# A change to a kernel

A Trainium2 kernel in Tile for eight cores. Each change is traced through the code before it is run; then its result is given, and at the end why.

## The reference

~~~python
import numpy as np
import jax
import jax.numpy as jnp
def _softmax(x, axis=-1):
    return jax.nn.softmax(x, axis=axis)
def _gelu(x):
    return jax.nn.gelu(x, approximate=True)
def _silu(x):
    return jax.nn.silu(x)
def _sigmoid(x):
    return jax.nn.sigmoid(x)
def _layernorm(x, axis=-1, eps=1e-05):
    m = jnp.mean(x, axis=axis, keepdims=True)
    v = jnp.var(x, axis=axis, keepdims=True)
    return (x - m) / jnp.sqrt(v + eps)
def _scatter_add(tgt, idx, src, axis=0):
    return tgt.at[idx].add(src)
def _segment_sum(src, seg, n):
    return jax.ops.segment_sum(src, seg, n)
kernel_name = 'mk_xattn_ffn_d1_seqx_r8_43a415'
def setup_float32(seed: int=0):
    np.random.seed(seed)
    _w = jnp.asarray
    def _rec_inputs():
        import jax
        import jax.numpy as jnp
        _rk = jax.random.key(0)
        x = -0.0002928 + 1 * jax.random.normal(jax.random.fold_in(_rk, 1), (128, 64, 128), jnp.float32)
        _lenS = 64 - jax.random.randint(jax.random.fold_in(_rk, 7), (128,), 0, max(1, 64 // 4) + 1, jnp.int32)
        _lenS2 = 64 - jax.random.randint(jax.random.fold_in(_rk, 8), (128,), 0, max(1, 64 // 4) + 1, jnp.int32)
        _ctx_1024P = jax.random.normal(jax.random.fold_in(_rk, 11), (128, 16, 128), jnp.float32)
        _ctx_1024c = jax.random.dirichlet(jax.random.fold_in(_rk, 511), 0.3 * jnp.ones((16,), jnp.float32), (128, 64))
        _ctx_1024t = jnp.einsum('bsk,bkd->bsd', _ctx_1024c, _ctx_1024P)
        _ctx_1024t = _ctx_1024t * jax.lax.rsqrt(jnp.mean(jnp.square(_ctx_1024t)) + 1e-12) * 0.953939
        ctx_1024 = -1.39393e-06 + 0.999914 * (_ctx_1024t + 0.3 * jax.random.normal(jax.random.fold_in(_rk, 611), (128, 64, 128), jnp.float32))
        return (x, ctx_1024)
    x, ctx_1024 = _rec_inputs()
    def _L0_xattn_setup():
        import jax, jax.numpy as jnp
        import numpy as np
        D_MODEL = 128
        NUM_HEADS = 16
        D_K = D_MODEL // NUM_HEADS
        def _split_heads(x, B, S):
            return x.reshape(B, S, NUM_HEADS, D_K).transpose(0, 2, 1, 3)
        key = jax.random.key(0)
        ks = jax.random.split(key, 12)
        B, S, D = (2, 256, D_MODEL)
        s = 1.0 / np.sqrt(D)
        inp = {'Q': jax.random.normal(ks[0], (B, S, D), jnp.float32), 'K': jax.random.normal(ks[1], (B, S, D), jnp.float32), 'V': jax.random.normal(ks[2], (B, S, D), jnp.float32), 'Wq': jax.random.normal(ks[3], (D, D), jnp.float32) * s, 'bq': jax.random.normal(ks[4], (D,), jnp.float32) * s, 'Wk': jax.random.normal(ks[5], (D, D), jnp.float32) * s, 'bk': jax.random.normal(ks[6], (D,), jnp.float32) * s, 'Wv': jax.random.normal(ks[7], (D, D), jnp.float32) * s, 'bv': jax.random.normal(ks[8], (D,), jnp.float32) * s, 'Wo': jax.random.normal(ks[9], (D, D), jnp.float32) * s, 'bo': jax.random.normal(ks[10], (D,), jnp.float32) * s}
        return inp
    _L0_xattn_all = _L0_xattn_setup()
    _L0_xattn_in = {k: v for k, v in _L0_xattn_all.items() if k in ('Wq', 'bq', 'Wk', 'bk', 'Wv', 'bv', 'Wo', 'bo')}
    del _L0_xattn_all
    def _L0_ffn_setup():
        import jax, jax.numpy as jnp
        import numpy as np
        D_MODEL, D_FF, N_EXP = (128, 512, 8)
        key = jax.random.key(0)
        ks = jax.random.split(key, 8)
        s = lambda fan_in: 1.0 / np.sqrt(fan_in)
        x = jax.random.normal(ks[0], (4, 256, D_MODEL), dtype=jnp.float32)
        Wr = jax.random.uniform(ks[1], (N_EXP, D_MODEL), jnp.float32, -s(D_MODEL), s(D_MODEL))
        br = jax.random.uniform(ks[2], (N_EXP,), jnp.float32, -s(D_MODEL), s(D_MODEL))
        W1 = jax.random.uniform(ks[3], (N_EXP, D_FF, D_MODEL), jnp.float32, -s(D_MODEL), s(D_MODEL))
        b1 = jax.random.uniform(ks[4], (N_EXP, D_FF), jnp.float32, -s(D_MODEL), s(D_MODEL))
        W2 = jax.random.uniform(ks[5], (N_EXP, D_MODEL, D_FF), jnp.float32, -s(D_FF), s(D_FF))
        b2 = jax.random.uniform(ks[6], (N_EXP, D_MODEL), jnp.float32, -s(D_FF), s(D_FF))
        return {'x': x, 'Wr': Wr, 'br': br, 'W1': W1, 'b1': b1, 'W2': W2, 'b2': b2}
    _L0_ffn_all = _L0_ffn_setup()
    _L0_ffn_in = {k: v for k, v in _L0_ffn_all.items() if k in ('Wr', 'br', 'W1', 'b1', 'W2', 'b2')}
    del _L0_ffn_all
    return {'x': x, 'ctx_1024': ctx_1024, 'L0_xattn_Wq': _L0_xattn_in['Wq'], 'L0_xattn_bq': _L0_xattn_in['bq'], 'L0_xattn_Wk': _L0_xattn_in['Wk'], 'L0_xattn_bk': _L0_xattn_in['bk'], 'L0_xattn_Wv': _L0_xattn_in['Wv'], 'L0_xattn_bv': _L0_xattn_in['bv'], 'L0_xattn_Wo': _L0_xattn_in['Wo'], 'L0_xattn_bo': _L0_xattn_in['bo'], 'L0_ffn_Wr': _L0_ffn_in['Wr'], 'L0_ffn_br': _L0_ffn_in['br'], 'L0_ffn_W1': _L0_ffn_in['W1'], 'L0_ffn_b1': _L0_ffn_in['b1'], 'L0_ffn_W2': _L0_ffn_in['W2'], 'L0_ffn_b2': _L0_ffn_in['b2']}
def reference_float32(x, ctx_1024, L0_xattn_Wq, L0_xattn_bq, L0_xattn_Wk, L0_xattn_bk, L0_xattn_Wv, L0_xattn_bv, L0_xattn_Wo, L0_xattn_bo, L0_ffn_Wr, L0_ffn_br, L0_ffn_W1, L0_ffn_b1, L0_ffn_W2, L0_ffn_b2):
    import jax
    import jax.numpy as jnp
    def _L0_xattn_ref(Q, K, V, Wq, bq, Wk, bk, Wv, bv, Wo, bo):
        import jax, jax.numpy as jnp
        import numpy as np
        D_MODEL = 128
        NUM_HEADS = 16
        D_K = D_MODEL // NUM_HEADS
        def _split_heads(x, B, S):
            return x.reshape(B, S, NUM_HEADS, D_K).transpose(0, 2, 1, 3)
        B, S, D = Q.shape
        q = _split_heads(Q @ Wq.T + bq, B, S)
        k = _split_heads(K @ Wk.T + bk, B, S)
        v = _split_heads(V @ Wv.T + bv, B, S)
        scale = 1.0 / np.sqrt(D_K).astype(np.float32)
        scores = jnp.einsum('bhqd,bhkd->bhqk', q, k) * scale
        probs = jax.nn.softmax(scores, axis=-1)
        out = jnp.einsum('bhqk,bhkd->bhqd', probs, v)
        out = out.transpose(0, 2, 1, 3).reshape(B, S, D)
        return out @ Wo.T + bo
    def _L0_ffn_ref(x, Wr, br, W1, b1, W2, b2):
        import jax, jax.numpy as jnp
        import numpy as np
        D_MODEL, D_FF, N_EXP = (128, 512, 8)
        B, S, D = x.shape
        xf = x.reshape(-1, D)
        logits = xf @ Wr.T + br
        expert_idx = jnp.argmax(logits, axis=-1)
        h = jax.nn.relu(jnp.einsum('td,efd->etf', xf, W1) + b1[:, None, :])
        y = jnp.einsum('etf,edf->etd', h, W2) + b2[:, None, :]
        out = y[expert_idx, jnp.arange(xf.shape[0])]
        return out.reshape(B, S, D)
    x = x + _L0_xattn_ref(_layernorm(x, axis=-1), ctx_1024, ctx_1024, L0_xattn_Wq, L0_xattn_bq, L0_xattn_Wk, L0_xattn_bk, L0_xattn_Wv, L0_xattn_bv, L0_xattn_Wo, L0_xattn_bo)
    x = x + _L0_ffn_ref(_layernorm(x, axis=-1), L0_ffn_Wr, L0_ffn_br, L0_ffn_W1, L0_ffn_b1, L0_ffn_W2, L0_ffn_b2)
    return x
_drawn_inputs = setup_float32
def setup_float32(seed=0):
    import zlib
    import numpy as np
    out = dict(_drawn_inputs(seed))
    spreads = {}
    factors = {'L0_xattn_bk': 8.0, 'L0_ffn_b1': 3.258}
    for name, (base, spread) in spreads.items():
        noise = np.random.default_rng([zlib.crc32(name.encode()), seed]).standard_normal(out[name].shape)
        drawn = base * np.exp(spread * noise) if base else spread * noise
        out[name] = jnp.asarray(drawn.astype(out[name].dtype))
    for name, factor in factors.items():
        out[name] = (out[name] * factor).astype(out[name].dtype)
    return out
def setup_inputs():
    return {k: jnp.asarray(v).astype(jnp.bfloat16) for k, v in setup_float32(0).items()}
def reference(**inputs):
    out = reference_float32(**{k: v.astype(jnp.float32) for k, v in inputs.items()})
    return jax.tree.map(lambda v: v.astype(jnp.bfloat16), out)
~~~

## The kernel

This version passes the check below. Lines that stand in the diff are not repeated here, as marked.

~~~python
from contextlib import ExitStack
from concourse import bass, mybir
from concourse.masks import make_identity
BF = mybir.dt.bfloat16
F16 = mybir.dt.float16
F32 = mybir.dt.float32
I32 = mybir.dt.int32
ALU = mybir.AluOpType
ACTF = mybir.ActivationFunctionType
AX = mybir.AxisListType
R8 = ("core_a", "core_b", "hbm")
SHIFT = 0.0625
SCALE = float(8 ** -0.5)
NORM_LIMIT = 224.0
FORCE_SLOW = False
def input_shard_spec():
    return {
        "x": (R8, None, None),
        "ctx_1024": (R8, None, None),
        "L0_ffn_W1": (R8, None, None),
        "L0_ffn_b1": (R8, None),
        "L0_ffn_W2": (R8, None, None),
    }
def kernel(tc, ins, outs):
    nc = tc.nc
    V, S, G, P = nc.vector, nc.scalar, nc.gpsimd, nc.tensor
    groups = [list(range(8))]
# ... lines 28 to 38 stand in the diff
            hold = ExitStack()
            for i in insts:
                hold.enter_context(tc.issue_after(i.ins))
            return hold
        S.preload_act_table_set("natural_log_exp_and_others")
        X = const.tile([128, 2, 4, 128], BF, name="X")
        C = const.tile([128, 2, 4, 128], BF, name="C")
        xv = ins["x"][:, :, :].rearrange("b s d -> (b s) d").rearrange("(g b p s) d -> g p b (s d)", g=2, b=2, s=2)
        cv = ins["ctx_1024"][:, :, :].rearrange("b s d -> (b s) d").rearrange("(g b p s) d -> g p b (s d)", g=2, b=2, s=2)
        Wn = const.tile([128, 4, 128], BF, name="Wn")
        W1n = const.tile([128, 4, 128], BF, name="W1n")
        W2n = const.tile([128, 512], BF, name="W2n")
        Wrn = const.tile([8, 128], BF, name="Wrn")
        bq_h = const.tile([128, 1], BF, name="bq_h")
        bv_r = const.tile([128, 128], BF, name="bv_r")
        bo_r = const.tile([128, 128], BF, name="bo_r")
        br_r = const.tile([128, 8], BF, name="br_r")
        b1_r = const.tile([128, 512], BF, name="b1_r")
        b2_r = const.tile([128, 1024], BF, name="b2_r")
        def pair(t, g):
            return t[:, g].rearrange("p (b s) d -> p b (s d)", b=2)
        def every_row(ap, n):
            return ap.unsqueeze(0).to_broadcast([128, n])
        nc.sync.dma_start(out=pair(X, 0), in_=xv[0])
        nc.scalar.dma_start(out=Wn[:, 1], in_=ins["L0_xattn_Wk"][:, :])
        nc.sync.dma_start(out=pair(C, 0), in_=cv[0])
        nc.scalar.dma_start(out=Wn[:, 0], in_=ins["L0_xattn_Wq"][:, :])
        nc.sync.dma_start(out=Wn[:, 2], in_=ins["L0_xattn_Wv"][:, :])
        nc.sync.dma_start(out=bq_h[:], in_=ins["L0_xattn_bq"][:].unsqueeze(1))
        nc.sync.dma_start(out=pair(C, 1), in_=cv[1])
        nc.sync.dma_start(out=pair(X, 1), in_=xv[1])
        nc.sync.dma_start(out=bv_r[:], in_=every_row(ins["L0_xattn_bv"][:], 128))
        nc.sync.dma_start(out=W1n[:], in_=ins["L0_ffn_W1"][0].rearrange("(b f) d -> f b d", f=128))
        nc.sync.dma_start(out=b1_r[:], in_=ins["L0_ffn_b1"][0:1, :].to_broadcast([128, 512]))
        nc.sync.dma_start(out=W2n[:], in_=ins["L0_ffn_W2"][0])
        nc.sync.dma_start(out=Wn[:, 3], in_=ins["L0_xattn_Wo"][:, :])
        nc.sync.dma_start(out=bo_r[:], in_=every_row(ins["L0_xattn_bo"][:], 128))
        nc.sync.dma_start(out=Wrn[:], in_=ins["L0_ffn_Wr"][:, :])
        nc.sync.dma_start(out=br_r[:], in_=every_row(ins["L0_ffn_br"][:], 8))
        nc.sync.dma_start(out=b2_r[:], in_=every_row(ins["L0_ffn_b2"][:, :].rearrange("e d -> (e d)"), 1024))
        ident = const.tile([128, 128], BF, name="ident")
        make_identity(nc, ident[:])
        eps = const.tile([128, 1], F32, name="eps")
        G.memset(eps[:], 1e-5)
        m16 = const.tile([128, 16], F32, name="m16")
        G.memset(m16[:], 1.0)
        G.affine_select(out=m16[:], in_=m16[:], pattern=[[-8, 16]], compare_op=ALU.is_ge, fill=0.0, base=0, channel_multiplier=1)
        G.affine_select(out=m16[:], in_=m16[:], pattern=[[8, 16]], compare_op=ALU.is_ge, fill=0.0, base=7, channel_multiplier=-1)
        m8 = const.tile([128, 8], F32, name="m8")
        G.tensor_tensor(out=m8[:], in0=m16[:, 0:8], in1=m16[:, 8:16], op=ALU.add)
        bq_c = const.tile([128, 1], F32, name="bq_c")
        G.tensor_copy(out=bq_c[:], in_=bq_h[:])
        VaM = const.tile([128, 2, 2112], BF, name="VaM")
        G.memset(VaM[:, 0].bitcast(F32), 0.0)
        hm = const.tile([128, 576], BF, name="hm")
        V.memset(hm[:].bitcast(F32), 0.0)
        def diag(t, b, n):
            a = 8 + 16 * b
            return t[64 * b:64 * b + 64, a:a + 32 * n].rearrange("p (h x) -> p h x", x=32)[:, :, 0:8]
        def window(t, h):
            a = 32 * h + 8 - 8 * (h % 2)
            return t[:, a:a + 32]
        for b in range(2):
            V.memset(diag(hm, b, 16), 1.0)
        ones = const.tile([128, 128], BF, name="ones")
        G.memset(ones[:], 1.0)
        cap = const.tile([128, 128], BF, name="cap")
        G.memset(cap[:], NORM_LIMIT / 128.0)
        tri = const.tile([128, 128], BF, name="tri")
# ... lines 108 to 113 stand in the diff
        e128 = const.tile([128, 8], F32, name="e128")
        G.iota(e128[:], pattern=[[128, 8]], base=0, channel_multiplier=0, allow_small_or_imprecise_dtypes=True)
        e128h = const.tile([128, 8], BF, name="e128h")
        G.tensor_copy(out=e128h[:], in_=e128[:])
        d8 = const.tile([128, 8], F32, name="d8")
        G.iota(d8[:], pattern=[[-1, 8]], base=8, channel_multiplier=0, allow_small_or_imprecise_dtypes=True)
        iota = const.tile([128, 1024], F16, name="iota")
        G.iota(iota[:], pattern=[[1, 1024]], base=0, channel_multiplier=0, allow_small_or_imprecise_dtypes=True)
        pcol = const.tile([128, 8], F32, name="pcol")
        G.iota(pcol[:], pattern=[[128, 8]], base=0, channel_multiplier=1, allow_small_or_imprecise_dtypes=True)
        idf16 = const.tile([128, 128], F16, name="idf16")
        G.tensor_copy(out=idf16[:], in_=ident[:])
        idf32 = const.tile([128, 128], F32, name="idf32")
        G.tensor_copy(out=idf32[:], in_=ident[:])
        m16b = const.tile([128, 16], BF, name="m16b")
        G.tensor_copy(out=m16b[:], in_=m16[:])
        wst = const.tile([4, 2], F32, name="wst")
        G.memset(wst[:], 1.0)
        G.affine_select(out=wst[:, 0:1], in_=wst[:, 0:1], pattern=[[0, 1]], compare_op=ALU.is_ge, fill=0.0, base=1, channel_multiplier=-1)
        G.affine_select(out=wst[:, 1:2], in_=wst[:, 1:2], pattern=[[0, 1]], compare_op=ALU.is_ge, fill=0.0, base=-2, channel_multiplier=1)
        QT = const.tile([128, 2, 512], BF, name="QT")
        QM = const.tile([128, 2, 8, 512], BF, name="QM")
        KT = const.tile([128, 2, 512], BF, name="KT")
        OT = const.tile([128, 2, 2, 256], BF, name="OT")
        WT = const.tile([128, 3, 128], BF, name="WT")
        WoZ = const.tile([128, 4, 128], BF, name="WoZ")
        WrT = const.tile([128, 8], BF, name="WrT")
        Wmine = const.tile([128, 1024], BF, name="Wmine")
        Wall = const.tile([128, 8, 1024], BF, name="Wall")
        smax = const.tile([128, 2, 4], F32, name="smax")
        G.memset(smax[:], 0.0)
        def rstd_of(mv, name):
            r = work.tile([128, 4], F32, name=name)
# ... lines 147 to 160 stand in the diff
            for j in range(4):
                V.bn_stats(out=st6[:, j], in_=src(j))
            for j in range(4):
                V.bn_aggr(out=mv[:, j], in_=st6[:, j])
            return mv
        def weights_a():
            pw = pg(BF)
            for i in (1, 0, 2):
# ... lines 169 to 175 stand in the diff
            return ap.rearrange("d (w x p) -> d w x p", x=4, w=4)
        def kproj_a(g):
# ... lines 178 to 190 stand in the diff
            for w in range(4):
                P.matmul(out=pv[:, w * 128:(w + 1) * 128], lhsT=cT[:, w * 128:(w + 1) * 128], rhs=WT[:, 2], start=False, stop=(w == 3))
            for b in range(2):
                (V.tensor_copy if b else S.copy)(out=diag(VaM[:, g], b, 64), in_=pv[64 * b:64 * b + 64].rearrange("p (h d) -> p h d", d=8))
        def qproj_a(g):
            mv = stats_of(lambda j: X[:, g, j], "mv1")
            r, last = rstd_of(mv, "r1")
            return mv, r, last
        def qproj_b(g, mv, r):
            xn = work.tile([128, 4, 128], BF, name="xn")
            for j in range(4):
                V.tensor_scalar(out=xn[:, j], in0=X[:, g, j], scalar1=mv[:, j, 0:1], scalar2=r[:, j:j + 1], op0=ALU.subtract, op1=ALU.mult)
            px = pg(BF)
# ... lines 204 to 213 stand in the diff
                    last["G"] = G.tensor_scalar(out=QM[:, g, s], in0=QT[:, g], scalar1=m8[:, s:s + 1], scalar2=1.0, op0=ALU.mult, op1=ALU.mult)
                elif s == 4:
                    last["S"] = S.mul(out=QM[:, g, s], in_=QT[:, g], mul=m8[:, s:s + 1])
                else:
                    last["V"] = V.tensor_scalar(out=QM[:, g, s], in0=QT[:, g], scalar1=m8[:, s:s + 1], scalar2=None, op0=ALU.mult)
            return list(last.values())
        sqs = {}
        def guard_squares(g):
            sq = work.tile([128, 2, 512], BF, name="sq")
            G.tensor_tensor(out=sq[:, 0], in0=QT[:, g], in1=QT[:, g], op=ALU.mult)
            G.tensor_tensor(out=sq[:, 1], in0=KT[:, g], in1=KT[:, g], op=ALU.mult)
            sqs[g] = sq
        def guard_stats(g):
            sq = sqs[g]
            pn = pg(F32, 128)
            for a in range(2):
                for j in range(4):
                    P.matmul(out=pn[:, (a * 4 + j) * 16:(a * 4 + j + 1) * 16], lhsT=sq[:, a, j * 128:(j + 1) * 128], rhs=m16b[:], start=True, stop=True)
            V.tensor_reduce(out=smax[:, g, 0:2], in_=pn[:].rearrange("p (a b) -> p a b", a=2), axis=AX.X, op=ALU.max)
        def attn(g, slow=False):
            if slow:
                for s in range(8):
# ... lines 236 to 263 stand in the diff
                    pt = pg(BF, 1024)
                    bs = slice(64 * b, 64 * b + 64)
                    for h in range(16):
                        P.transpose(out=pt[bs, h * 64:(h + 1) * 64], in_=En[bs, h], identity=ident[bs, bs])
                    V.tensor_copy(out=E[bs].rearrange("p h q -> p (h q)"), in_=pt[bs])
            pend = [scores(0), scores(1)]
            yield
            for w in range(4):
                probs(w, pend.pop(0))
                if w < 2:
                    pend.append(scores(w + 2))
                for x in range(2):
                    for h2 in range(2):
                        for c in range(4):
                            h = 8 * x + 2 * c + h2
                            P.matmul(out=pav[x][32 * c:32 * c + 32, w * 64:(w + 1) * 64], lhsT=window(VaM[:, g, w * 512:], h), rhs=Es[:, w, h], start=(w == 0 and h2 == 0), stop=False)
                if w % 2:
                    u = w // 2
                    for x in range(2):
                        for h2 in range(2):
                            for c in range(4):
                                h = 8 * x + 2 * c + h2
                                P.matmul(out=pav[x][32 * c:32 * c + 32, 256 + u * 128:256 + (u + 1) * 128].rearrange("p (r q) -> p r q", r=2), lhsT=window(hm[:], h), rhs=Es[:, 2 * u:2 * u + 2, h], start=False, stop=(u == 1 and h2 == 1))
                yield
            for x in range(2):
                rec = work.tile([128, 256], F32, name="rec")
                S.activation(out=rec[:], in_=pav[x][:, 256:512], func=ACTF.Ln)
                S.activation(out=rec[:], in_=rec[:], func=ACTF.Exp, scale=-1.0)
                V.tensor_tensor(
                    out=OT[:, g, x].rearrange("d (s w p) -> d w s p", s=2, w=4),
                    in0=pav[x][:, 0:256].rearrange("d (w s p) -> d w s p", s=2, w=4),
# ... lines 295 to 315 stand in the diff
            pl = pg(F32, 32)
            pl3 = pl[:].rearrange("p (j e) -> p j e", j=4)
            P.matmul(out=pl3, lhsT=ident[:], rhs=br_r[:].unsqueeze(1).to_broadcast([128, 4, 8]), start=True, stop=False)
            for j in range(4):
                P.matmul(out=pl3[:, j], lhsT=xT[:, j * 128:(j + 1) * 128], rhs=WrT[:], start=False, stop=(j == 3))
            mx = work.tile([128, 4], F32, name="mx")
            V.tensor_reduce(out=mx[:], in_=pl3, axis=AX.X, op=ALU.max)
            w = work.tile([128, 4, 8], F32, name="w")
            V.tensor_tensor(out=w[:], in0=pl3, in1=mx[:].unsqueeze(2).to_broadcast([128, 4, 8]), op=ALU.is_equal)
            V.tensor_tensor(out=w[:], in0=w[:], in1=d8[:].unsqueeze(1).to_broadcast([128, 4, 8]), op=ALU.mult)
            V.tensor_reduce(out=mx[:], in_=w[:], axis=AX.X, op=ALU.max)
            oh = work.tile([128, 4, 8], BF, name="oh")
            V.tensor_tensor(out=oh[:], in0=w[:], in1=mx[:].unsqueeze(2).to_broadcast([128, 4, 8]), op=ALU.is_equal)
            pr = pg(F32, 40)
            pr3 = pr[:, 0:32].rearrange("p (j e) -> p j e", j=4)
            P.matmul(out=pr3, lhsT=ident[:], rhs=e128h[:].unsqueeze(1).to_broadcast([128, 4, 8]), start=True, stop=False)
            P.matmul(out=pr3, lhsT=tri[:], rhs=oh[:], start=False, stop=False)
            for s in range(1, 4):
                P.matmul(out=pr3[:, s:], lhsT=ones[:], rhs=oh[:, 0:4 - s], start=False, stop=False)
            for j in range(4):
                P.matmul(out=pr[:, 32:40], lhsT=cap[:], rhs=oh[:, j], start=False, stop=(j == 3))
            pos = pick(oh, pr3, "pos")
            return xn, oh, pos, pr
        def pick(oh, vals, name):
            t = work.tile([128, 4, 8], F32, name=name + "t")
            V.tensor_tensor(out=t[:], in0=vals, in1=oh[:], op=ALU.mult)
            o = work.tile([128, 4], F32, name=name)
            V.tensor_reduce(out=o[:], in_=t[:], axis=AX.X, op=ALU.add)
            return o
        def matrices(pos, pool_share):
            ph = work.tile([128, 4], F16, name="ph")
            V.tensor_copy(out=ph[:], in_=pos[:])
            Pm = work.tile([128, 4, 1024], BF, name="Pm", bufs=2)
            for j in range(4):
                V.tensor_scalar(out=Pm[:, j], in0=iota[:], scalar1=pos[:, j:j + 1], scalar2=None, op0=ALU.is_equal)
            pp = pg()
            for j in range(4):
                P.matmul(out=pp[:, j * 128:(j + 1) * 128], lhsT=ph[:, j:j + 1].to_broadcast([128, 128]), rhs=idf16[:], start=True, stop=True)
            prow = work.tile([128, 512], F16, name="prow")
            S.copy(out=prow[:], in_=pp[:])
            PT = work.tile([128, 8, 512], BF, name="PT", bufs=2)
            for e in range(8):
                if e in pool_share:
                    G.tensor_scalar(out=PT[:, e], in0=prow[:], scalar1=pcol[:, e:e + 1], scalar2=None, op0=ALU.is_equal)
# ... lines 360 to 366 stand in the diff
            pw = pg(BF)
            for k in range(4):
                P.transpose(out=pw[:, k * 128:(k + 1) * 128], in_=WoP[:, k], identity=ident[:])
            V.tensor_copy(out=WoZ[:].rearrange("p a b -> p (a b)"), in_=pw[:])
# ... lines 371 to 386 stand in the diff
                P.transpose(out=p2[:, f * 128:(f + 1) * 128], in_=W2n[:, f * 128:(f + 1) * 128], identity=ident[:])
            V.tensor_copy(out=Wmine[:, 512:1024], in_=p2[:])
            gather(Wall, Wmine)
        def gather(dst, src):
            with tc.collective(replica_groups=groups, shared_outs=[dst[:]], sems=1) as cc:
                (recv,) = cc.sems
                inc = cc.remote_dma_broadcast_einops(dst[:], src[:], remote_sem=recv, repeat="R p f -> S p R f")
                cc.wait_inc(recv, inc, acquire=[dst[:]])
# ... lines 395 to 455 stand in the diff
        def slow_group(g):
# ... lines 457 to 466 stand in the diff
                a = work.tile([128, 4], F32, name="ap")
                b = work.tile([128, 4], F32, name="bp")
                V.tensor_scalar(out=t[:], in0=rank[:], scalar1=-128.0 * p, scalar2=None, op0=ALU.add)
                V.tensor_scalar(out=a[:], in0=t[:], scalar1=0.0, scalar2=None, op0=ALU.is_ge)
                V.tensor_scalar(out=b[:], in0=t[:], scalar1=128.0, scalar2=None, op0=ALU.is_lt)
                V.tensor_tensor(out=a[:], in0=a[:], in1=b[:], op=ALU.mult)
                V.tensor_tensor(out=t[:], in0=t[:], in1=esel[:], op=ALU.add)
                V.tensor_scalar(out=t[:], in0=t[:], scalar1=1.0, scalar2=None, op0=ALU.add)
                V.tensor_tensor(out=t[:], in0=t[:], in1=a[:], op=ALU.mult)
                V.tensor_scalar(out=t[:], in0=t[:], scalar1=-1.0, scalar2=None, op0=ALU.add)
                Pm, PT = matrices(t, ())
                experts(xn, Pm, PT, pyu, p == 3)
            emit(g, 0, pyu)
            emit(g, 1, pyu)
        allst = const.tile([128, 8, 8], F32, name="allst")
        flag = const.tile([1, 1], I32, name="flag")
        def make_flag():
            gather(allst, smax[:].rearrange("p a b -> p (a b)"))
            m = work.tile([128, 8], F32, name="fm")
            V.tensor_reduce(out=m[:], in_=allst[:].rearrange("p r c -> p c r"), axis=AX.X, op=ALU.max)
            m4 = work.tile([128, 4], F32, name="fm4")
            V.tensor_tensor(out=m4[:], in0=m[:, 0:4], in1=m[:, 4:8], op=ALU.max)
            pf = pg(F32, 130)
            P.transpose(out=pf[0:4, 0:128], in_=m4[:], identity=idf32[:])
            m1 = work.tile([4, 1], F32, name="fm1")
            V.tensor_reduce(out=m1[:], in_=pf[0:4, 0:128], axis=AX.X, op=ALU.max)
            pf2 = pf[:, 128:130]
            P.matmul(out=pf2[0:1, :], lhsT=m1[:], rhs=wst[:], start=True, stop=True)
            m0 = work.tile([1, 1], F32, name="fm0")
            V.tensor_reduce(out=m0[:], in_=pf2[0:1, :], axis=AX.X, op=ALU.max)
            V.tensor_scalar(out=flag[:], in0=m0[:], scalar1=-1.0 if FORCE_SLOW else NORM_LIMIT, scalar2=None, op0=ALU.is_gt)
        def heavy(g):
            rt = route(g)
            V.tensor_reduce(out=smax[:, g, 2:3], in_=rt[3][:, 32:40], axis=AX.X, op=ALU.max)
# ... lines 501 to 529 stand in the diff
            guard_stats(0)
            guard_stats(1)
            x1, m1 = heavy(1)
            moe(0, x0, *m0)
            make_flag()
            moe(1, x1, *m1)
        fl = nc.values_load(flag[0:1, 0:1], min_val=0, max_val=1)
        with tc.If(fl != 0):
            slow_group(0)
            slow_group(1)
~~~

## The check

Each version is built for the chip and then run in the instruction-level simulator with its race detector on. The run must end, and the outputs must be finite and agree with the reference within bounds. A version can fail by a data race, a semaphore race, a deadlock, NaN or inf, wrong values, a read of memory that it has not written, or a refusal by the build. The simulator fills memory that was never written with NaN and refuses most reads of bytes that still belong to an earlier tile. Tile gives a tile its slot at its first write; tiles of one tag take their slots in the order in which the code first writes them, while other ready work may be reordered; a deadlock over slots is found when the kernel is built. The race detector takes semaphore waits and drains, with what follows from them, as order. Queue order serves between TensorE's matmuls and transposes, except in the row-tile case below; on another engine it does not order a compute instruction's write after an earlier compute instruction's read, whatever the distance. It also counts as data races, when nothing orders them, two engines on one PSUM bank and 32-partition quadrant, reads included; two matmuls from different row tiles of one tiling mode into one bank and quadrant; and two Pool instructions in which different Q7 cores both read or both write the same 16 partitions, the cores being counted from each operand's start partition. A wait on an engine's compute instruction covers its earlier compute instructions. Most reads of SBUF or PSUM bytes last written under another tensor's name are refused, padding included.

## Change 1, to the kernel above

~~~diff
--- before.py
+++ after.py
@@ -28,11 +28,13 @@
     with ExitStack() as st:
         const = st.enter_context(tc.tile_pool(name="const", bufs=1))
         work = st.enter_context(tc.tile_pool(name="work", bufs=2))
-        ps_s = st.enter_context(tc.tile_pool(name="ps_s", bufs=2, space=bass.MemoryType.PSUM))
+        ps_s = st.enter_context(tc.tile_pool(name="ps_s", bufs=4, space=bass.MemoryType.PSUM))
         ps_a = st.enter_context(tc.tile_pool(name="ps_a", bufs=2, space=bass.MemoryType.PSUM))
         ps_g = st.enter_context(tc.tile_pool(name="ps_g", bufs=2, space=bass.MemoryType.PSUM))
         def pg(dt=F32, n=512):
             return ps_g.tile([128, n], dt, name="pg", tag="pg")
+        def ps1():
+            return ps_s.tile([128, 512], F32, name="ps", tag="ps")
         def pa(dt=F32, n=512):
             return ps_a.tile([128, n], dt, name="pa", tag="pa")
         def after(*insts):
@@ -108,6 +110,8 @@
         G.affine_select(out=tri[:], in_=ones[:], pattern=[[1, 128]], compare_op=ALU.is_ge, fill=0.0, base=-1, channel_multiplier=-1)
         ident8 = const.tile([128, 128], BF, name="ident8")
         G.tensor_scalar(out=ident8[:], in0=ident[:], scalar1=1.0 / (128.0 * SHIFT), scalar2=None, op0=ALU.mult)
+        cen = const.tile([128, 128], BF, name="cen")
+        G.tensor_scalar(out=cen[:], in0=ident[:], scalar1=-1.0 / 128.0, scalar2=None, op0=ALU.add)
         WoP = const.tile([128, 4, 128], BF, name="WoP")
         G.memset(WoP[:].bitcast(F32), 0.0)
         G.memset(VaM[:, 1].bitcast(F32), 0.0)
@@ -147,14 +151,6 @@
             S.activation(out=r[:], in_=mv[:, :, 1], func=ACTF.Ln, bias=eps[:])
             last = S.activation(out=r[:], in_=r[:], func=ACTF.Exp, scale=-0.5)
             return r, last
-        def normalize(src, mv, r, dst):
-            sh = work.tile([128, 4], F32, name="sh")
-            V.scalar_tensor_tensor(out=sh[:], in0=mv[:, :, 0], scalar=-1.0, in1=r[:], op0=ALU.mult, op1=ALU.mult)
-            for j in (2, 0, 3, 1):
-                if j >= 2:
-                    S.activation(out=dst[:, j], in_=src(j), func=ACTF.Identity, scale=r[:, j:j + 1], bias=sh[:, j:j + 1])
-                else:
-                    V.tensor_scalar(out=dst[:, j], in0=src(j), scalar1=mv[:, j, 0:1], scalar2=r[:, j:j + 1], op0=ALU.subtract, op1=ALU.mult)
         def stats_of(src, name):
             st6 = work.tile([128, 4, 6], F32, name=name + "6")
             mv = work.tile([128, 4, 2], F32, name=name)
@@ -169,7 +165,7 @@
                 P.transpose(out=pw[:, i * 128:(i + 1) * 128], in_=Wn[:, i], identity=ident[:])
             return pw
         def weights_a2(pw):
-            S.copy(out=WT[:].rearrange("p a b -> p (a b)"), in_=pw[:, 0:384])
+            V.tensor_copy(out=WT[:].rearrange("p a b -> p (a b)"), in_=pw[:, 0:384])
         def perm(ap):
             return ap.rearrange("d (x w p) -> d w x p", x=4, w=4)
         def split(ap):
@@ -178,13 +174,15 @@
             pc = pg(BF)
             for j in range(4):
                 P.transpose(out=pc[:, j * 128:(j + 1) * 128], in_=C[:, g, j], identity=ident[:])
+            return pc
+        def kproj_c(g, pc):
             cT = work.tile([128, 512], BF, name="cT")
             (V.tensor_copy if g else S.copy)(out=split(cT[:]), in_=perm(pc[:]))
             return cT
         def kproj_b(g, cT):
             pk = pg()
             P.matmul(out=pk[:], lhsT=WT[:, 1], rhs=cT[:], start=True, stop=True)
-            S.copy(out=KT[:, g], in_=pk[:])
+            (V.tensor_copy if g else S.copy)(out=KT[:, g], in_=pk[:])
         def vproj(g, cT):
             pv = pg()
             P.matmul(out=pv[:].rearrange("p (a b) -> p a b", a=4), lhsT=ident[:], rhs=bv_r[:].unsqueeze(1).to_broadcast([128, 4, 128]), start=True, stop=False)
@@ -204,10 +202,14 @@
             for j in range(4):
                 P.transpose(out=px[:, j * 128:(j + 1) * 128], in_=xn[:, j], identity=ident[:])
             xT = work.tile([128, 512], BF, name="xT")
-            V.tensor_copy(out=split(xT[:]), in_=perm(px[:]))
+            xcopy = V.tensor_copy(out=split(xT[:]), in_=perm(px[:]))
+            return xT, xcopy
+        def qproj_c(g, xT):
             pq = pg()
             P.matmul(out=pq[:], lhsT=WT[:, 0], rhs=xT[:], start=True, stop=True)
-            S.activation(out=QT[:, g], in_=pq[:], func=ACTF.Identity, bias=bq_c[:])
+            qcopy = S.activation(out=QT[:, g], in_=pq[:], func=ACTF.Identity, bias=bq_c[:])
+            return qcopy
+        def qmask(g):
             last = {}
             for s in range(8):
                 if s in (2, 6):
@@ -236,28 +238,29 @@
                     V.tensor_scalar(out=QM[:, g, s], in0=KT[:, g], scalar1=m8[:, s:s + 1], scalar2=None, op0=ALU.mult)
             kv = KT[:, g].rearrange("d (i k) -> d i k", i=8)
             qn = QT[:, g].rearrange("d (i k) -> d i k", i=8)
-            qv = QM[:, g].rearrange("d s (i q) -> d i s q", i=8)
+            qv = QM[:, g].rearrange("d s (i q) -> d s i q", i=8)
             pav = [pa(), pa()]
             Es = work.tile([128, 4, 16, 64], BF, name="E", bufs=2)
             def scores(w):
-                ps = ps_s.tile([128, 2, 512], F32, name="ps", tag="ps")
+                ps = [ps1(), ps1()]
                 for b in range(2):
-                    i = 2 * w + b
                     for hf in range(2):
                         rs = slice(64 * hf, 64 * hf + 64)
-                        P.matmul(out=ps[64 * b:64 * b + 64, hf], lhsT=(qn if slow else kv)[rs, i], rhs=qv[rs, i], start=True, stop=True)
+                        P.matmul(out=ps[hf][64 * b:64 * b + 64], lhsT=(qn if slow else kv)[rs, 2 * w + b], rhs=qv[rs, :, 2 * w + b], start=True, stop=True)
                 return ps
             def probs(w, ps):
                 E = Es[:, w]
-                psf = ps[:].rearrange("p a b -> p (a b)")
                 if not slow:
-                    S.activation(out=E.rearrange("p h q -> p (h q)"), in_=psf, func=ACTF.Exp, scale=SCALE)
+                    for hf in range(2):
+                        S.activation(out=E[:, 8 * hf:8 * hf + 8].rearrange("p h q -> p (h q)"), in_=ps[hf][:], func=ACTF.Exp, scale=SCALE)
                     return
-                ps3 = ps[:].rearrange("p a (s k) -> p (a s) k", k=64)
                 mx = work.tile([128, 16], F32, name="smx")
-                V.tensor_reduce(out=mx[:], in_=ps3, axis=AX.X, op=ALU.max)
                 D = work.tile([128, 16, 64], F32, name="D", bufs=1)
-                V.tensor_tensor(out=D[:], in0=ps3, in1=mx[:].unsqueeze(2).to_broadcast([128, 16, 64]), op=ALU.subtract)
+                for hf in range(2):
+                    hs = slice(8 * hf, 8 * hf + 8)
+                    ps3 = ps[hf][:].rearrange("p (s k) -> p s k", k=64)
+                    V.tensor_reduce(out=mx[:, hs], in_=ps3, axis=AX.X, op=ALU.max)
+                    V.tensor_tensor(out=D[:, hs], in0=ps3, in1=mx[:, hs].unsqueeze(2).to_broadcast([128, 8, 64]), op=ALU.subtract)
                 En = work.tile([128, 16, 64], BF, name="En", bufs=1)
                 S.activation(out=En[:], in_=D[:], func=ACTF.Exp, scale=SCALE)
                 for b in range(2):
@@ -295,21 +298,29 @@
                     in1=rec[:].rearrange("d (w s p) -> d w s p", s=2, w=4),
                     op=ALU.mult,
                 )
-        def x1_matmuls(pz, g, last):
-            P.matmul(out=pz[:], lhsT=ident[:], rhs=X[:, g].rearrange("p j d -> p (j d)"), start=True, stop=False)
-            P.matmul(out=pz[:].rearrange("p (a b) -> p a b", a=4), lhsT=ident[:], rhs=bo_r[:].unsqueeze(1).to_broadcast([128, 4, 128]), start=False, stop=False)
+        def x1_matmuls(pz, g, tiles, last):
+            n = len(tiles)
+            a, b = tiles[0], tiles[-1] + 1
+            P.matmul(out=pz[:], lhsT=ident[:], rhs=X[:, g, a:b].rearrange("p j d -> p (j d)"), start=True, stop=False)
+            P.matmul(out=pz[:].rearrange("p (a b) -> p a b", a=n), lhsT=ident[:], rhs=bo_r[:].unsqueeze(1).to_broadcast([128, n, 128]), start=False, stop=False)
             for x in range(2):
-                for j in range(4):
-                    P.matmul(out=pz[:, j * 128:(j + 1) * 128], lhsT=OT[:, g, x, (j % 2) * 128:(j % 2 + 1) * 128], rhs=WoZ[:, 2 * x + j // 2], start=False, stop=(last and x == 1 and j == 3))
+                for j in tiles:
+                    P.matmul(out=pz[:, (j - a) * 128:(j - a + 1) * 128], lhsT=OT[:, g, x, (j % 2) * 128:(j % 2 + 1) * 128], rhs=WoZ[:, 2 * x + j // 2], start=False, stop=(last and x == 1 and j == b - 1))
+        def x1_halves(g):
+            halves = [pa(F32, 256), pa(F32, 256)]
+            for c in range(2):
+                x1_matmuls(halves[c], g, [2 * c, 2 * c + 1], False)
+            return halves
         def route(g):
             pz = pg()
-            x1_matmuls(pz, g, True)
+            x1_matmuls(pz, g, [0, 1, 2, 3], True)
             mv = stats_of(lambda j: pz[:, j * 128:(j + 1) * 128], "mv2")
             r, _ = rstd_of(mv, "r2")
             xn = work.tile([128, 4, 128], BF, name="xn2")
             px = pg(BF)
-            normalize(lambda j: pz[:, j * 128:(j + 1) * 128], mv, r, xn)
-            for j in (2, 0, 3, 1):
+            for j in range(4):
+                V.tensor_scalar(out=xn[:, j], in0=pz[:, j * 128:(j + 1) * 128], scalar1=mv[:, j, 0:1], scalar2=r[:, j:j + 1], op0=ALU.subtract, op1=ALU.mult)
+            for j in range(4):
                 P.transpose(out=px[:, j * 128:(j + 1) * 128], in_=xn[:, j], identity=ident[:])
             xT = work.tile([128, 512], BF, name="xT2")
             V.tensor_copy(out=xT[:], in_=px[:])
@@ -360,7 +371,7 @@
                 else:
                     V.tensor_scalar(out=PT[:, e], in0=prow[:], scalar1=pcol[:, e:e + 1], scalar2=None, op0=ALU.is_equal)
             return Pm, PT
-        def weights_b():
+        def weights_o():
             for x in range(2):
                 for b in range(2):
                     G.tensor_copy(out=WoP[:, 2 * x + b].rearrange("p (c b r) -> p c b r", c=4, b=2)[:, :, b], in_=Wn[:, 3, x * 64:(x + 1) * 64].rearrange("p (c r) -> p c r", c=4))
@@ -371,16 +382,15 @@
             pr_ = pg(BF)
             P.transpose(out=pr_[:, 0:8], in_=Wrn[:], identity=ident[0:8, 0:8])
             V.tensor_copy(out=WrT[:], in_=pr_[:, 0:8])
-            rs = const.tile([128, 4], F32, name="rs")
-            V.tensor_reduce(out=rs[:], in_=W1n[:], axis=AX.X, op=ALU.add)
-            V.tensor_scalar(out=rs[:], in0=rs[:], scalar1=-1.0 / 128, scalar2=None, op0=ALU.mult)
-            W1c = const.tile([128, 4, 128], BF, name="W1c")
+        def weights_b():
+            pt = pg(BF)
             for f in range(4):
-                V.tensor_scalar(out=W1c[:, f], in0=W1n[:, f], scalar1=rs[:, f:f + 1], scalar2=None, op0=ALU.add)
+                P.transpose(out=pt[:, f * 128:(f + 1) * 128], in_=W1n[:, f], identity=ident[:])
+            W1T = const.tile([128, 512], BF, name="W1T")
+            V.tensor_copy(out=W1T[:], in_=pt[:])
             p1 = pg()
             P.matmul(out=p1[:], lhsT=ident8[:], rhs=b1_r[:], start=True, stop=False)
-            for f in range(4):
-                P.matmul(out=p1[:, f * 128:(f + 1) * 128], lhsT=W1c[:, f], rhs=ident[:], start=False, stop=(f == 3))
+            P.matmul(out=p1[:], lhsT=cen[:], rhs=W1T[:], start=False, stop=True)
             V.tensor_copy(out=Wmine[:, 0:512], in_=p1[:])
             p2 = pg(BF)
             for f in range(4):
@@ -395,61 +405,62 @@
         ov = outs[0][:, :, :].rearrange("b s d -> (b s d)").rearrange("(r g c p f) -> g c p r f", r=8, g=2, p=128, c=2)
         def experts(xn, Pm, PT, pyu, last):
             xs = work.tile([128, 1024], BF, name="xs")
-            pd = ps_s.tile([128, 2, 512], F32, name="ps", tag="ps")
             for hf in range(2):
-                px = pd[:, hf]
+                px = ps1()
                 for j in range(4):
-                    P.matmul(out=px, lhsT=xn[:, j], rhs=Pm[:, j, hf * 512:(hf + 1) * 512], start=(j == 0), stop=(j == 3))
+                    P.matmul(out=px[:], lhsT=xn[:, j], rhs=Pm[:, j, hf * 512:(hf + 1) * 512], start=(j == 0), stop=(j == 3))
                 if hf:
-                    S.activation(out=xs[:, 512:1024], in_=px, func=ACTF.Copy, bias=SHIFT)
+                    S.activation(out=xs[:, 512:1024], in_=px[:], func=ACTF.Copy, bias=SHIFT)
                 else:
-                    V.tensor_scalar(out=xs[:, 0:512], in0=px, scalar1=SHIFT, scalar2=None, op0=ALU.add)
+                    V.tensor_scalar(out=xs[:, 0:512], in0=px[:], scalar1=SHIFT, scalar2=None, op0=ALU.add)
             Y = work.tile([128, 8, 128], BF, name="Y")
             Hs = {}
-            def up(e2):
-                ph = ps_s.tile([128, 2, 512], F32, name="ps", tag="ps")
-                H = work.tile([128, 2, 512], BF, name="H", bufs=3)
+            def up(e):
+                ph = ps1()
+                H = work.tile([128, 512], BF, name="H", bufs=4)
+                for f in range(4):
+                    P.matmul(out=ph[:, f * 128:(f + 1) * 128], lhsT=Wall[:, e, f * 128:(f + 1) * 128], rhs=xs[:, e * 128:(e + 1) * 128], start=True, stop=True)
+                if e % 2:
+                    V.tensor_relu(out=H[:], in_=ph[:])
+                else:
+                    S.activation(out=H[:], in_=ph[:], func=ACTF.Relu)
+                Hs[e] = H
+            def down(e2):
+                py = ps1()
+                P.matmul(out=py[:, 0:256], lhsT=ident[:], rhs=b2_r[:, e2 * 256:(e2 + 1) * 256], start=True, stop=False)
                 for k in range(2):
                     e = 2 * e2 + k
                     for f in range(4):
-                        P.matmul(out=ph[:, k, f * 128:(f + 1) * 128], lhsT=Wall[:, e, f * 128:(f + 1) * 128], rhs=xs[:, e * 128:(e + 1) * 128], start=True, stop=True)
-                S.activation(out=H[:, 0], in_=ph[:, 0], func=ACTF.Relu)
-                V.tensor_relu(out=H[:, 1], in_=ph[:, 1])
-                Hs[e2] = H, ph
-            def down(e2):
-                H, ph = Hs[e2]
-                py = ph[:, 0, 0:256]
-                P.matmul(out=py, lhsT=ident[:], rhs=b2_r[:, e2 * 256:(e2 + 1) * 256], start=True, stop=False)
-                for k in range(2):
-                    e = 2 * e2 + k
-                    for f in range(4):
-                        P.matmul(out=py[:, k * 128:(k + 1) * 128], lhsT=H[:, k, f * 128:(f + 1) * 128], rhs=Wall[:, e, 512 + f * 128:512 + (f + 1) * 128], start=False, stop=(k == 1 and f == 3))
-                S.copy(out=Y[:, 2 * e2:2 * e2 + 2].rearrange("p a b -> p (a b)"), in_=py)
+                        P.matmul(out=py[:, k * 128:(k + 1) * 128], lhsT=Hs[e][:, f * 128:(f + 1) * 128], rhs=Wall[:, e, 512 + f * 128:512 + (f + 1) * 128], start=False, stop=(k == 1 and f == 3))
+                S.copy(out=Y[:, 2 * e2:2 * e2 + 2].rearrange("p a b -> p (a b)"), in_=py[:, 0:256])
             def back(e2):
                 for j in range(4):
                     for e in (2 * e2, 2 * e2 + 1):
-                        P.matmul(out=pyu[:, j * 128:(j + 1) * 128], lhsT=PT[:, e, j * 128:(j + 1) * 128], rhs=Y[:, e], start=False, stop=(last and e == 7 and j == 3))
+                        P.matmul(out=pyu[j // 2][:, (j % 2) * 128:(j % 2 + 1) * 128], lhsT=PT[:, e, j * 128:(j + 1) * 128], rhs=Y[:, e], start=False, stop=(last and e == 7 and j % 2 == 1))
             up(0)
             up(1)
+            up(2)
             down(0)
-            up(2)
+            up(3)
+            up(4)
             down(1)
             back(0)
-            up(3)
+            up(5)
+            up(6)
             down(2)
             back(1)
+            up(7)
             down(3)
             back(2)
             back(3)
         res = [[const.tile([128, 256], BF, name=f"res{g}{c}") for c in range(2)] for g in range(2)]
         every = [[const.tile([128, 8, 256], BF, name=f"every{g}{c}") for c in range(2)] for g in range(2)]
         def emit(g, c, pyu):
-            (V.tensor_copy if c else S.copy)(out=res[g][c][:], in_=pyu[:, c * 256:(c + 1) * 256])
+            (V.tensor_copy if c else S.copy)(out=res[g][c][:], in_=pyu[c][:])
             gather(every[g][c], res[g][c])
             nc.sync.dma_start(out=ov[g, c], in_=every[g][c][:])
         def moe(g, xn, Pm, PT):
-            pyu = pa()
-            x1_matmuls(pyu, g, False)
+            pyu = x1_halves(g)
             experts(xn, Pm, PT, pyu, True)
             emit(g, 0, pyu)
             emit(g, 1, pyu)
@@ -457,10 +468,8 @@
             for _ in attn(g, slow=True):
                 pass
             xn, oh, rank, _ = route(g)
-            accp = pa()
             esel = pick(oh, e128[:].unsqueeze(1).to_broadcast([128, 4, 8]), "esel")
-            pyu = accp
-            x1_matmuls(pyu, g, False)
+            pyu = x1_halves(g)
             V.tensor_tensor(out=rank[:], in0=rank[:], in1=esel[:], op=ALU.subtract)
             for p in range(4):
                 t = work.tile([128, 4], F32, name="tp")
@@ -501,29 +510,36 @@
             return rt[0], matrices(rt[2], (3, 7))
         with tc.block(schedule_with_timeline_sim=True):
             pw = weights_a()
-            mv, r, last = qproj_a(0)
-            c0 = kproj_a(0)
-            with after(last):
-                weights_a2(pw)
-            done = qproj_b(0, mv, r)
+            mv, r, r0 = qproj_a(0)
+            pc = kproj_a(0)
+            weights_a2(pw)
+            with after(r0):
+                c0 = kproj_c(0, pc)
             kproj_b(0, c0)
+            xT, xc0 = qproj_b(0, mv, r)
+            q0 = qproj_c(0, xT)
+            done = qmask(0)
             a0 = attn(0)
             next(a0)
-            with after(*done):
+            with after(xc0):
+                mv, r, _ = qproj_a(1)
+            with after(q0, *done):
+                next(a0)
                 vproj(0, c0)
-                next(a0)
-                c1 = kproj_a(1)
-                mv, r, _ = qproj_a(1)
-                done = qproj_b(1, mv, r)
+                c1 = kproj_c(1, kproj_a(1))
+                xT, _ = qproj_b(1, mv, r)
+                qproj_c(1, xT)
+                done = qmask(1)
                 kproj_b(1, c1)
                 next(a0)
-                weights_b()
+                weights_o()
                 vproj(1, c1)
                 for _ in a0:
                     pass
             with after(*done):
                 guard_squares(0)
                 guard_squares(1)
+                weights_b()
             x0, m0 = heavy(0)
             for _ in attn(1):
                 pass
~~~

### Trace

1. The hunks, in order.
 - `ps_s` goes from `bufs=2` to `bufs=4`, and `ps1()` makes one-bank [128, 512] F32 tiles under tag "ps".
 - `cen` is a new BF constant. `normalize` is removed.
 - The `WT` copy moves from S to V. `kproj_a` splits into `kproj_a`/`kproj_c`. The `KT` copy goes to V for g=1.
 - `qproj_b` splits into `qproj_b`, `qproj_c` and `qmask`.
 - `scores`/`probs` use two one-bank tiles instead of one two-bank tile, and `qv` changes axis order.
 - `x1_matmuls` takes a tile list. `x1_halves` makes two 256-column "pa" tiles.
 - `route` normalises on V only.
 - `weights_b` splits into `weights_o` and `weights_b`, which now uses `cen` and `W1T`.
 - `experts` works on single banks with H `bufs=4`. `emit`, `moe` and `slow_group` follow `pyu` as a list.
 - The schedule block is reordered.

2. PSUM space. Before, `ps_s` held 2 tiles of 4 KiB per partition, which is 4 banks, with 2 in `ps_a` and 2 in `ps_g`. Now it is 4 × 1 bank + 2 + 2 = 8 banks. It fits exactly.

3. Do the scores of different row tiles meet in one bank? The matmul reads `rs = slice(64 * hf, ...)` and writes `ps[hf][64 * b:64 * b + 64]`. hf=0 and hf=1 are different row tiles, and they write different tiles, hence different banks. b=0 and b=1 share a row tile and write other quadrants. This keeps to what the Trainium skill's PSUM page requires for row tiles.
 `qv[rs, :, 2 * w + b]` is [64, 8, 64], the same shape and elements as the old `qv[rs, i]`. In `probs`, `E[:, 8*hf:8*hf+8]` takes 512 columns from `ps[hf]`, so the head order is as before.

4. "ps" slots in attention. `pend = [scores(0), scores(1)]` takes 4 tiles. `probs(0)` reads two, then `scores(2)` takes those two. `probs(1)` then frees the pair for `scores(3)`. No cycle arises.

5. "ps" and H slots in `experts`. px0 and px1 are released by the copies into `xs`. `up(0)`, `up(1)`, `up(2)` and `down(0)` are four tiles. `up(3)` reuses the bank of `up(0)` after its relu.
 H0..H3 fill four slots. `up(4)` needs H0, which `down(0)`, written earlier, has read. `up(5)` takes H1, also read by `down(0)`. `up(6)` takes H2, read by `down(1)`, which comes before it. `up(7)` takes H3, also read by `down(1)`. Each release precedes its need.

6. "pg" slots, two of them. `pw` and `pc` are held together. `weights_a2(pw)` frees the first and `kproj_c` the second, and only then come `pk`, `px` and `pq`. In the later block `pv`, `pc`, `px` and `pq` come one after another with their copies. In `route`, `pz` and `px` coexist, and both are read before `pl` and `pr` need a third and fourth. `x1_halves` needs two "pa" slots, which the previous `pav` pair gives back after its final multiplies. No deadlock is visible.

7. Is the centring still right? `cen` is ident − 1/128, so its entries are 127/128 and −1/128, both exact in BF. It is symmetric. `cen.T @ W1T` gives W1T[d, f] minus its mean over d, which is what `rs` and `W1c` produced. The first matmul into `p1` starts the bank and the second accumulates over the same 512 columns. `W1T` is written in full from `pt` before it is read. G reads and writes only SBUF for `cen`.

8. `x1_matmuls` with tiles [2, 3]: a=2, b=4, n=2, and the columns are (j−2)·128, so 0 and 128. `back` writes `pyu[j // 2]` at `(j % 2) * 128`, which agrees. `emit(g, c, pyu)` reads `pyu[c]`, 256 columns. The indices agree.

9. Scheduling edges. `after(r0)` holds the S copy of c0 behind an S activation that depends on X only. `after(xc0)` holds the V statistics for g=1 behind a V copy. `after(q0, *done)` waits on instructions written earlier. All these edges point backwards in code order, so they form no cycle among themselves.

10. Moved reads: who writes `VaM[:, 0]` before its first read? The writers are `G.memset(VaM[:, 0].bitcast(F32), 0.0)` and the last line of `vproj`, `out=diag(VaM[:, g], b, 64)`, which writes the V blocks for all four w at once.
 The reader is inside `attn`: `lhsT=window(VaM[:, g, w * 512:], h)`. The generator's yields are one after `pend = [...]` and one at the end of each w.
 - First `next(a0)`: `scores(0)` and `scores(1)`, then yield.
 - Second `next(a0)`: w=0, meaning `probs(0)`, `scores(2)`, and 16 matmuls into `pav` columns 0:64 reading `VaM[:, 0, 0:512]` windows.
 
 The old block wrote `vproj(0, c0)` and then the second `next(a0)`. The new block writes `next(a0)` and then `vproj(0, c0)`.

11. Could scheduling still put the V values in place first? Dependencies are taken from the order in which the code writes accesses. The w=0 matmuls depend on the memset, and `vproj`'s two copies become writes that must follow those reads. Nothing lets the later write overtake them. So w=0 of group 0 multiplies its probabilities by zeros. The order is synchronised, so this is no race, and the bytes were written by the memset, so it is neither NaN nor a refused read.

12. What follows in the output? The denominator comes from `hm` and `Es`, which are right, so `rec` is finite. `OT` for w=0 is 0 · rec = 0. The third `next(a0)` handles w=1 after `vproj(0, c0)`, so w=1..3 are right. Group 0 has 512 rows per core; 128 of them lose the attention sum, Wo's product included, and keep only x + bo. On all eight cores that is 1024 of 8192 rows. The layer norm, the argmax routing and the expert outputs of those rows change as well. An attention term that averages V of about unit scale is far above BF rounding.

13. Does the slow path repair it? `slow_group` runs `attn(g, slow=True)` after both `vproj` calls and would rewrite the outputs, but only under `tc.If(fl != 0)`. The flag needs a squared norm, or 1.75 times an expert's count in a group, above 224. A head's squared K norm over 8 elements is expected near 8. A count must pass 128 where the mean is 64. The flag is most likely 0, though the printed lines do not fix it.

14. Ranking. Slots, banks, shapes and edges close. The one fault is the zero V read at w=0 of group 0, certain on every schedule as long as the fast path's result stands. The forecast is a run that ends, with finite outputs that disagree with the reference.

Verdict before the run: it gives wrong values (chance of passing: 4 in 100).

### Result

The version gave wrong values.

~~~text
AssertionError: relative error 1.834417e-01 > 2e-2
assert 0.1834416901597753 < 0.02
~~~

## Trying a fix

Steps 10 to 12 of the trace already found this fault: the w=0 matmuls of group 0 read `VaM[:, 0]` as the memset left it. The relative error of 1.834417e-01 against the bound of 2e-2, with no NaN and no race named, fits zeros in 1024 of 8192 rows. A repair has to write `vproj(0, c0)` before the second `next(a0)`.

~~~diff
--- before.py
+++ after.py
@@ -525,6 +525,6 @@
                 mv, r, _ = qproj_a(1)
             with after(q0, *done):
+                vproj(0, c0)
                 next(a0)
-                vproj(0, c0)
                 c1 = kproj_c(1, kproj_a(1))
                 xT, _ = qproj_b(1, mv, r)
~~~

With the swap, both diagonal copies of `vproj(0, c0)` are written before the first window read of `VaM[:, 0]`, so w=0 waits for them and uses the V values. `pv` takes a "pg" slot after earlier tiles whose copies are already written, and `cT` of group 0 is read sooner, so no slot cycle arises. The other printed reorderings keep writer before reader. What remains is a second fault hidden by the first, for instance in the new expert pipeline or the centring. Chance of passing: 90 in 100.

The patched version passed the check.

The pass confirms that the order of `vproj(0, c0)` and the second `next(a0)` was the fault; the patched version was not run on a chip. The patch cures it, and adds no order beyond the read's own need for V. It gives up one part of the change: w=0 of group 0 written ahead of `vproj`. The other hunks passed together, and none was tested alone.

## Why change 1 failed

The deciding rule lies in how dependencies are traced: an access depends on what the code wrote before it, so a producer written after its reader is held behind that reader. Before the change, the old block wrote `vproj(0, c0)` ahead of the second `next(a0)`, and that alone protected w=0. A chip would compute the same zeros, because the emitted semaphores enforce that order (not run on a chip).

The trace in hindsight. Step 10 decided it by setting the order of `vproj(0, c0)` and the second `next(a0)` in the old block against the new; step 11 fixed the direction of the dependency. The counts hold: 16 matmuls, 128 of 512 rows, 1024 of 8192.

Step 9 is false in "an S activation that depends on X only": the first activation in `rstd_of`, whose `r` the second reads, also reads `bias=eps[:]`, written by a G memset. No cycle follows.

Step 13 is false in "The flag needs a squared norm": `wst` is 1 in its first column for partitions 0 and 1 only, so `make_flag` compares the sum of the largest squared Q norm and the largest squared K norm with 224. The step left the flag open; the wrong output shows that the slow path did not put these rows right.

Step 6 is too wide where it says that the previous `pav` pair gives back the slots of `x1_halves`. That holds for `moe(0)`; in `moe(1)` the two "pa" slots come from the `pyu` halves of `moe(0)`, released after the copies in `emit`. No deadlock follows. The slots, banks and centring of steps 2 to 8 also stand in the patched version, which passed the check with them.

To carry over. When a change moves a call past a `next()` on a generator, list which buffers that step of the generator reads and whether their real writer still comes earlier in the code. A buffer cleared to zero beforehand can turn a late writer into finite wrong values, with no race and no NaN reported.
